# A change to a kernel

A Trainium2 kernel in raw Bass. Each change is traced through the code before it is run; then its result is given, and at the end why.

## The inputs

From the reference program:

~~~python
kernel_name = 'mk_flamingo_gated_d4_seqx_r8_8a6472'
~~~

The reference program's inputs, by name, type and shape:

~~~text
x: float32 [4, 512, 128]
ctx_1024: float32 [4, 77, 128]
mask_BxSxS2_bk0: bool [4, 512, 77]
mask_Bx1x1xS2_bf1: bool [4, 1, 1, 77]
g_xattn: float32 [4]
g_ffn: float32 [4]
L0_xattn_Wq: float32 [128, 128]
L0_xattn_bq: float32 [128]
L0_xattn_Wk: float32 [128, 128]
L0_xattn_bk: float32 [128]
L0_xattn_Wv: float32 [128, 128]
L0_xattn_bv: float32 [128]
L0_xattn_Wo: float32 [128, 128]
L0_xattn_bo: float32 [128]
L0_ffn_router_w: float32 [128, 8]
L0_ffn_router_b: float32 [8]
L0_ffn_expert_w: float32 [8, 128, 128]
L0_ffn_expert_b: float32 [8, 128]
L1_xattn_Wq: float32 [128, 128]
L1_xattn_Wk: float32 [128, 128]
L1_xattn_Wv: float32 [128, 128]
L1_xattn_gq: float32 [128]
L1_xattn_bq: float32 [128]
L1_xattn_gk: float32 [128]
L1_xattn_bk: float32 [128]
L1_xattn_gv: float32 [128]
L1_xattn_bv: float32 [128]
L1_ffn_gate_w: float32 [8, 128]
L1_ffn_wg: float32 [8, 512, 128]
L1_ffn_bg: float32 [8, 512]
L1_ffn_wi: float32 [8, 512, 128]
L1_ffn_bi: float32 [8, 512]
L1_ffn_wo: float32 [8, 128, 512]
L1_ffn_bo: float32 [8, 128]
L2_xattn_Wq: float32 [128, 1024]
L2_xattn_bq: float32 [1024]
L2_xattn_Wk: float32 [128, 1024]
L2_xattn_bk: float32 [1024]
L2_xattn_Wv: float32 [128, 1024]
L2_xattn_bv: float32 [1024]
L2_xattn_Wo: float32 [1024, 128]
L2_xattn_bo: float32 [128]
L2_ffn_g1: float32 [128]
L2_ffn_Wq: float32 [128, 128]
L2_ffn_Wdkv: float32 [128, 64]
L2_ffn_Wuk: float32 [64, 128]
L2_ffn_Wuv: float32 [64, 128]
L2_ffn_Wo: float32 [128, 128]
L2_ffn_g2: float32 [128]
L2_ffn_gate_w: float32 [128, 8]
L2_ffn_w1: float32 [8, 128, 256]
L2_ffn_w2: float32 [8, 256, 128]
L3_xattn_w_q: float32 [128, 128]
L3_xattn_b_q: float32 [128]
L3_xattn_w_k: float32 [128, 128]
L3_xattn_b_k: float32 [128]
L3_xattn_w_v: float32 [128, 128]
L3_xattn_b_v: float32 [128]
L3_xattn_w_o: float32 [128, 128]
L3_xattn_b_o: float32 [128]
L3_ffn_Wp1: float32 [128, 128]
L3_ffn_bp1: float32 [128]
L3_ffn_Wp2: float32 [128, 8]
L3_ffn_bp2: float32 [8]
L3_ffn_W1: float32 [8, 128, 256]
L3_ffn_b1: float32 [8, 256]
L3_ffn_W2: float32 [8, 256, 128]
L3_ffn_b2: float32 [8, 128]
L3_ffn_Wo: float32 [128, 128]
L3_ffn_bo: float32 [128]
~~~

## The kernel

This version passes the check below. Parts that the changes do not touch are left out, as marked.

~~~python
import numpy as np
import concourse.bass as bass
from concourse import mybir
from contextlib import ExitStack
F32 = mybir.dt.float32
BF16 = mybir.dt.bfloat16
F16 = mybir.dt.float16
U8 = mybir.dt.uint8
ALU = mybir.AluOpType
ACT = mybir.ActivationFunctionType
AX = mybir.AxisListType
B, S, D = 4, 512, 128
KEYS = 77
H, HD = 16, 8
HD2 = 64
P = 128
TB = S // P
NT = B * TB
HK = H * KEYS
CK = B * KEYS
NC = -(-HK // P)
# ... lines 22 to 35 left out
X0, F0, X1, F1, X2, MLA, MOE, X3, F3 = range(9)
KV1 = 2
ROUNDS = {X0: 1, F0: 1, X1: 2, F1: 1, X2: 1, MLA: 2, MOE: 1, X3: 1, F3: 1}
TURNED = {X0: 1, F0: 1, X1: 2, F1: 1, X2: 1, MLA: 1, MOE: 1, X3: 1, F3: 1}
# ... lines 40 to 43 left out
X_NEW = {X0: NT, F0: B + NT, X1: NT, F1: B + NT * E, X2: NT, MLA: B, MOE: NT * E, X3: B + NT, F3: B}
XNEW0 = {s: 2 + sum(X_NEW[i] for i in range(s)) for s in range(10)}
LAYER = {X0: 0, X1: 1, X2: 2, X3: 3}
KV_PS0 = {X0: 0, X1: 2, X2: 3, X3: 3 + H}
KV_SB0 = {X0: 0, X2: 2, X3: 2 + H}
FOLD = {X0: 0, X1: 1, X3: 2}
UNIT0 = {F1: 0, MOE: B * E * J1}
# ... lines 51 to 58 left out
def skewed_loop(eng, steps, total, unroll):
    deep = max(lag for _, lag in steps)
    turns = (total - deep) // unroll
    t = 0
    while t < total + deep:
        if t == deep and turns > 1:
            with eng.Fori(0, turns) as g:
                for i in range(unroll):
                    for f, lag in steps:
                        f(Tile(g, unroll, t + i - lag))
            t += turns * unroll
        else:
            for f, lag in steps:
                if 0 <= t - lag < total:
                    f(Tile(None, unroll, t - lag))
            t += 1
# ... lines 75 to 81 left out
GROUPS = {
    "a": [("ident", P), ("hm", H), ("desc", E), ("gates", 8), ("ctxT", CK),
          ("0wq", D), ("0wk", D), ("0wv", D), ("0wo", D), ("0b", 3), ("0bo", D)],
    "b": [("0we", E * D), ("0eb", D), ("0rw", E), ("0rb", E),
          ("1wq", D), ("1wkv", 2 * D), ("1gb", 6), ("1gw", E), ("1bo", D)],
    "c": [("2wqT", 8 * D), ("2wk", 8 * D), ("2wv", 8 * D), ("2wo", 8 * D), ("2b", 24), ("2bo", D), ("2cm", KEYS)],
    "d": [("mwq", D), ("mwd", LAT), ("mwuk", D), ("mwuv", D), ("mwo", D), ("mg", 2), ("mgw", E), ("mcm", P)],
    "e": [("3wq", D), ("3wk", D), ("3wv", D), ("3wo", D), ("3b", 3), ("3bo", D), ("rot", P),
# ... lines 90 to 101 left out
def build(nc, x_in, packed, w_ffn1, w_moe, w_ffn3, rope, mask1, mask3, out):
    ctx = ExitStack()
    with ctx:
# ... lines 105 to 109 left out
        def w(name, rows=P):
            a, n = PLACE[name]
            return W[0:rows, a:a + n]
        x = sb("x", [P, NT, D])
# ... lines 114 to 121 left out
        VBD = sb("VBD", [P, HK])
        att = sb("att", [P, 4, HK])
        PT = sb("PT", [P, 2, NC, P])
        C = sb("C", [P, B * HK])
        U = sb("U", [P, 3 * E * HID1])
        mask_u8 = sb("mask_u8", [P, NT * KEYS], U8)
        mask3_u8 = sb("mask3_u8", [P, CK], U8)
# ... lines 129 to 133 left out
        stats = sb("stats", [P, NT, 6])
        mv = sb("mv", [P, NT, 2])
        ve = sb("ve", [P, NT])
        msq = sb("msq", [P, NT])
        rstd = sb("rstd", [P, NT])
# ... lines 139 to 145 left out
        w_all = sb("w_all", [P, NT, E])
        w_c = sb("w_c", [P, TB, E])
        G3 = sb("G3", [P, 6, B, E])
        hp_s = sb("hp_s", [P, B])
        m4 = sb("m4", [P, B, E])
        r_s = att[:, :, :].rearrange("p a n -> p (a n)")[:, 4096:4096 + S].rearrange("p (i d) -> p i d", d=D)
        att_flat = att[:, :, :].rearrange("p a n -> p (a n)")
        wT_s = att_flat[0:E, 2 * HK:2 * HK + B * S].rearrange("e (i p) -> e i p", p=P)
        wT_c = PT[0:E, 0, 0:TB, :]
        G = att[:, :, :].rearrange("p a n -> p (a n)")[:, 0:12 * NT * E].rearrange("p (k t e) -> p k t e", k=12, e=E)
        xn_at = (xn_s, PT[:, 1, 4:8, :])
        VBD_at = (VBD[:, :], att[:, 2, :])
        mask3_f = att[:, 1, 0:CK]
        kT_s = att[:, 0, 0:CK]
        vT_s = att[:, 0, CK:2 * CK]
        kA_s = att[:, 0, 2 * CK:3 * CK]
        kB_s = att[:, 0, 3 * CK:4 * CK]
        kT2 = att[:, 0:2, :].rearrange("p a n -> p (a n)").rearrange("p (c n) -> p c n", n=CK)
        vT2 = att[:, 2:4, :].rearrange("p a n -> p (a n)").rearrange("p (c n) -> p c n", n=CK)
        VWT = U[:, 4096:4096 + B * HK].rearrange("p (b n) -> p b n", b=B)
        y = U[:, 9100:9100 + NT * D].rearrange("p (t d) -> p t d", d=D)
        cosT = U[:, 11264:11264 + S]
        sinT = U[:, 11264 + S:11264 + 2 * S]
        WG1 = U[:, 0:E * HID1].rearrange("p (e n) -> p e n", e=E)
        WI1 = U[:, E * HID1:2 * E * HID1].rearrange("p (e n) -> p e n", e=E)
        WO1 = U[:, 2 * E * HID1:3 * E * HID1].rearrange("p (e j d) -> p e j d", e=E, d=D)
        bgi = sb("bgi", [P, 2, E, J1])
        W1M = U[:, 0:E * HID2].rearrange("p (e n) -> p e n", e=E)
        W2M = U[:, E * HID2:2 * E * HID2].rearrange("p (e j d) -> p e j d", e=E, d=D)
        W3F = U[:, 4096:4096 + E * SEL].rearrange("p (e n) -> p e n", e=E)
        mneg = C[:, 0:NT * KEYS].rearrange("p (t k) -> p t k", k=KEYS)
        KT = C[:, 0:B * S]
        VP = KBD[:, :, :].rearrange("p b n -> p (b n)")[:, 0:NT * H * PIECES * VE // 2].bitcast(BF16)\
            .rearrange("p (t h c d) -> p t h c d", h=H, c=PIECES, d=VE)
        v_rest = VBD[:, 0:S]
        PH = PT[:, :, :, :].rearrange("p a c n -> p (a c n)").bitcast(F16)\
            .rearrange("p (a l c n) -> p a l c n", a=2, l=2, n=P)
        rope_a, rope_b = PT[:, 0, 0:4, :].rearrange("p c n -> p (c n)"), PT[:, 1, 0:4, :].rearrange("p c n -> p (c n)")
        nb3 = C[:, 0:B * HK // 2].bitcast(BF16).rearrange("p (b n) -> p b n", b=B)
        qh = VBD[:, 0:2 * S].rearrange("p (a n) -> p a n", a=2)
        Pm = att[:, :, :].rearrange("p a n -> p (a n)")[:, 0:2 * TB * S].rearrange("p (a i n) -> p a i n", a=2, i=TB)
        o_s = C[:, B * S:2 * B * S].rearrange("p (t d) -> p t d", d=D)
        c_s = C[:, B * S:2 * B * S]
        R0 = 12 * NT * E
        sg = att_flat[:, R0:R0 + 2 * S].rearrange("p (a n) -> p a n", a=2)
        hh = att_flat[:, R0 + 2 * S:R0 + 4 * S].rearrange("p (a n) -> p a n", a=2)
        sel = att[:, 0:2, 0:SEL]
        wide = PT[:, :, 0:E, :]
        hsum = PT[:, :, E, :]
        ps = ctx.enter_context(nc.psum_tensor("ps", [P, 8, BANK], F32))
# ... lines 196 to 210 left out
        kbd, vbd, vw_ps, vw_sb, vw_bo = map(sem, ("kbd_done", "vbd_done", "vw_ps", "vw_sb", "vw_bo"))
        fold_ps, fold_act, fold_dve = sem("fold_ps"), sem("fold_act"), sem("fold_dve")
        staged, scores, scores_read, rowmax, shifted = map(sem, ("q_staged", "scores", "scores_read", "rowmax", "shifted"))
# ... lines 214 to 226 left out
        stored, scratch_w = sem("stored"), sem("w_staged")
        CREDITS = [(turned, 1), (turned_sb, 1), (vw_ps, 2), (vw_sb, 1), (e0_ps, 2), (e0_read, 2), (e0_summed, 2), (gated, 2), (down_ps, 2),
                   (m_expd, 4), (m_probsT, 3), (m_normed, 1), (m_summed, 1), (m_scores, 8), (m_probsT_ps, 6), (m_attn, 2),
                   (x_new, 2), (scores, 2), (scores_read, 1), (shifted, 1), (expd, 2), (probs, 2), (probsT_ps, 6),
                   (probsT, 3), (attn_out, 2)]
        def tiles_before(s):
            return LAYER[s] * NT
        def wait(eng, sm, value):
# ... lines 235 to 240 stand in the diff
            return bass.ds(b * TB + i, n)
        def cols(b, n=S):
            return bass.ds(b * n, n)
        def batch(t, b):
            v = t[:, bass.ds(b, 1)]
            return v.rearrange("p b n -> p (b n)") if len(v.shape) == 3 else v.rearrange("p b c n -> p (b c n)")
        def heads(a):
            return a.rearrange("p (h k) -> p h k", k=KEYS)
# ... lines 249 to 257 left out
        def starts(eng, s):
            if s > X0:
# ... lines 260 to 262 left out
        def _(sp):
# ... lines 264 to 279 left out
            sp.wait_ge(x_new, XNEW0[X2])
# ... lines 281 to 290 left out
        def _(pe):
            mm = pe.matmul
            ident = w("ident")
            pe.wait_ge(ld["a"], 16)
            def turn(nth, rounds, rows=P, s=None, b=0):
# ... lines 296 to 299 left out
                for i in range(TB):
                    t = pe.transpose(ps[:, bank, i * rows:(i + 1) * rows], xn_at[nth % 2][0:rows, i, :],
                                     ident[0:rows, 0:rows])
# ... lines 303 to 316 left out
            def route(s, b, weight):
                turned_copied(s, b)
                for i in range(TB):
                    t = mm(ps[:, 6, (b * TB + i) * E:(b * TB + i + 1) * E],
                           FT[:, (b * TB + i) * P:(b * TB + i + 1) * P], weight, start=True, stop=True)
                t.then_inc(router_ps, 1)
            def weighted_bias(n, rows):
                pe.wait_ge(w_ready, n + 1)
                for b in range(B):
                    for i in range(TB):
                        t = pe.transpose(ps[0:E, 2 + b, i * P:(i + 1) * P], w_all[:, b * TB + i, :], ident)
                    t.then_inc(wT_ps, 1)
                for b in range(B):
                    pe.wait_ge(wT_sb, n * B + b + 1)
                    for i in range(TB):
                        t = mm(ps[:, 2 + b, i * D:(i + 1) * D], wT_s[:, b * TB + i, :], rows, start=True, stop=True)
                    t.then_inc(wb_ps, 1)
            def fold_values(s, wo, b):
                n = FOLD[s] * B + b
                pe.wait_ge(vbd, n + 1)
# ... lines 337 to 343 stand in the diff
                starts(pe, s)
                if s in (X0, X3):
                    l = LAYER[s]
                    pe.wait_ge(ld["a" if s == X0 else "e"], 16)
                    mm(ps[:, 0, 0:CK], w(f"{l}wk"), w("ctxT"), start=True, stop=True).then_inc(kv_ps, 1)
                    mm(ps[:, 1, 0:CK], w(f"{l}wv"), w("ctxT"), start=True, stop=True).then_inc(kv_ps, 1)
                    pe.wait_ge(kv_sb, KV_SB0[s] + 2)
# ... lines 351 to 358 stand in the diff
                               w("ctxT")[:, b * KEYS:(b + 1) * KEYS], w("1wkv"), start=True, stop=True)
# ... lines 360 to 367 stand in the diff
                        if u >= 6:
                            pe.wait_ge(kv_sb, KV_SB0[X2] + u - 5)
                        wt = w("2wk") if u % 2 == 0 else w("2wv")
                        c = u // 2
                        mm(ps[:, u % 6, 0:CK], wt[:, c * D:(c + 1) * D], w("ctxT"), start=True, stop=True)\
                            .then_inc(kv_ps, 1)
                    pe.wait_ge(kv_sb, KV_SB0[X2] + H)
                    for u in range(3 * H):
# ... lines 376 to 380 left out
                        lhs = (w("2wqT")[rows, c * D:(c + 1) * D],
                               w("2b")[rows, c:c + 1].to_broadcast([HD2, P]),
                               w("2wo")[rows, c * D:(c + 1) * D])[k]
                        rhs = (kT2, kT2, vT2)[k][rows, c, :]
                        mm(ps[:, u % 6, 0:CK], lhs, rhs, start=True, stop=True).then_inc(fold_ps, 1)
                    pe.wait_ge(fold_act, 3 * H // 2)
                    pe.wait_ge(fold_dve, 3 * H // 2)
                    for b in range(B):
                        if b >= 2:
                            pe.wait_ge(fold_act, 3 * H // 2 + b - 1)
                        for c in range(NC):
                            m = P if c < NC - 1 else LAST
                            k = 3 * (b % 2) + c // 4
                            t = pe.transpose(ps[0:m, k, (c % 4) * D:(c % 4 + 1) * D], VWT[:, b, c * P:c * P + m],
                                             ident)
                        t.then_inc(fold_ps, 1)
            def cross(s):
                n0 = tiles_before(s)
                def score(t):
                    pe.wait_ge(staged, t.n + n0 + 1)
                    if s in (X1, X2):
                        pe.wait_ge(scores_read, t.n + (LAYER[s] - 1) * NT + 1)
                    else:
                        pe.wait_ge(shifted, t.n + n0 + 1)
                    causal = s == X2 and t.k % TB == 0
                    for c in range(3):
                        a, z = c * BANK, min((c + 1) * BANK, HK)
                        m = mm(flat[:, a:z], qs[:, t.slot(2), :], batch(KBD, t.group)[:, a:z],
                               start=True, stop=not (causal or s == X3))
                        if causal:
                            m = mm(flat[:, a:z], identb[:, :], cmaskb[:, a:z], start=False, stop=True)
                        if s == X3:
                            m = mm(flat[:, a:z], identb[:, :], batch(nb3, t.group)[:, a:z], start=False, stop=True)
# ... lines 414 to 419 stand in the diff
                            m = P if c < NC - 1 else LAST
# ... lines 421 to 427 stand in the diff
                        for c in range(4 * k, min(4 * k + 4, NC)):
                            m = P if c < NC - 1 else LAST
                            q = mm(ps[:, 6 + t.slot(2), 0:D], PT[0:m, t.slot(2), c, :],
                                   batch(VW, t.group)[0:m, c * D:(c + 1) * D], start=(c == 0), stop=(c == NC - 1))
                    q.then_inc(attn_out, 1)
                if s != X2:
# ... lines 434 to 446 stand in the diff
                bias = 1 if s == F1 else 0
                per = E * TB + bias
                x0 = XNEW0[s]
                pe.wait_ge(x_new, x0)
                def chunk(c):
                    def up(u):
                        e, j = divmod(u, J)
                        if s == F1:
# ... lines 455 to 457 left out
                        t = mm(ps[:, u % 2, :], wg[:, e, j * P:(j + 1) * P], FT[:, cols(c)], start=True, stop=True)
                        if wi is not None:
                            t = mm(ps[:, 2 + u % 2, :], wi[:, e, j * P:(j + 1) * P], FT[:, cols(c)],
                                   start=True, stop=True)
                        t.then_inc(up_ps, 1)
                    def down(u):
# ... lines 464 to 470 left out
                        for i in range(TB):
                            t = mm(ps[:, 4 + e % 2, i * D:(i + 1) * D], hh[:, u % 2, i * P:(i + 1) * P], wo[:, e, j, :],
# ... lines 473 to 475 left out
                    for u in range(1, units):
                        up(u)
                        if s == F1 and u == 1:
                            pe.wait_ge(scratch_w, c + 1)
                            for i in range(TB):
                                t = pe.transpose(ps[0:E, 6, i * P:(i + 1) * P], w_c[:, i, :], ident)
                            t.then_inc(wT_ps, 1)
                        down(u - 1)
                        if s == F1 and u == 2:
                            pe.wait_ge(wT_sb, c + B + 1)
                            for i in range(TB):
                                t = mm(ps[:, 7, i * D:(i + 1) * D], wT_c[:, i, :], w("1bo", E), start=True, stop=True)
                            t.then_inc(wb_ps, 1)
                    down(units - 1)
                with pe.Fori(0, B) as c:
                    chunk(c)
            keys_values(X0)
            def q0(b):
# ... lines 494 to 501 stand in the diff
            weighted_bias(0, w("0eb", E))
            def experts0(t):
                pe.wait_ge(e0_staged, t.n + 1)
                pe.wait_ge(e0_read, t.n + 1)
                for c in range(2):
                    m = mm(ps[:, 6 * t.slot(2) + c, :], qs[:, t.slot(2), :], w("0we")[:, c * BANK:(c + 1) * BANK],
                           start=True, stop=True)
                m.then_inc(e0_ps, 1)
            skewed_loop(pe, [(experts0, 0)], NT, TB)
            keys_values(X1)
            def q1(b):
                turned_copied(X1, b)
                for i in range(TB):
# ... lines 515 to 521 stand in the diff
            cross(X1)
            prepare(F1, lambda b: route(F1, b, w("1gw")))
            pe.wait_ge(ld["f1"], 16)
            experts(F1, J1, WG1, WI1, WO1)
            keys_values(X2)
            prepare(X2, None)
            cross(X2)
            pe.wait_ge(ld["d"], 16)
            def latents(b):
                turned_copied(MLA, b)
                mm(ps[:, 6, :], w("mwq"), xnT_s[:, :], start=True, stop=True).then_inc(mla_ps, 1)
                mm(ps[0:LAT, 5, :], w("mwd"), xnT_s[:, :], start=True, stop=True).then_inc(mla_ps, 1)
            prepare(MLA, latents)
            for b in range(B):
                pe.wait_ge(mla_sb, b * 2 + 2)
                for i in range(TB):
                    t = mm(ps[:, b, i * D:(i + 1) * D], c_s[0:LAT, b * S + i * P:b * S + (i + 1) * P], w("mwuv", LAT),
# ... lines 539 to 543 left out
                mm(ps[:, 4 + 2 * (b % 2), :], w("mwuk", LAT), c_s[0:LAT, b * S:(b + 1) * S], start=True, stop=True)\
# ... lines 545 to 549 left out
            def score(t):
# ... lines 551 to 553 left out
                for i in range(TB):
                    pe.wait_ge(m_expd, n * 4 + i + 1)
                    z = (i + 1) * P
                    mm(ps[:, i, i * P:z], identb[:, :], diagb[:, :], start=True, stop=False, skip_group_check=True)
                    mm(ps[:, i, 0:z], qh[:, t.slot(2), i * P:(i + 1) * P], KT[:, bass.ds(b * S, z)], start=False, stop=True,
                       skip_group_check=True).then_inc(m_scores, 1)
            def turn_probs(t):
                n = t.n
                for k in range(3):
                    pe.wait_ge(m_probsT, n * 3 + k + 1)
                    for c in range(4 * k, min(4 * k + 4, len(BLOCKS))):
# ... lines 565 to 567 left out
                        q = pe.transpose(ps[:, 4 + k, (c % 4) * P:(c % 4 + 1) * P],
                                         Pm[:, t.slot(2), i, j * P:(j + 1) * P], ident)
                    q.then_inc(m_probsT_ps, 1)
            def weigh(t):
# ... lines 572 to 574 left out
                for c, (i, j) in enumerate(BLOCKS):
                    if c % 4 == 0:
                        pe.wait_ge(m_probsT, n * 3 + c // 4 + 4)
                    for half in range(2):
                        q = mm(ps[:, 7, i * PIECES * VE:(i + 1) * PIECES * VE], PH[:, t.slot(2), half, c, :],
                               values_of(b, j, h), start=(j == 0 and half == 0), stop=(j == i and half == 1))
                q.then_inc(m_attn, 1)
            skewed_loop(pe, [(score, 0), (turn_probs, 1), (weigh, 2)], B * H, 2)
            pe.wait_ge(m_normed, B * H + 1)
            for b in range(B):
                for i in range(TB):
                    t = pe.transpose(ps[:, b, i * P:(i + 1) * P], o_s[:, b * TB + i, :], ident)
                t.then_inc(ot_ps, 1)
            for b in range(B):
                pe.wait_ge(ot_sb, b + 1)
                for i in range(TB):
                    t = mm(ps[:, 4 + b, i * D:(i + 1) * D], oT_s[b % 2][:, i * P:(i + 1) * P], w("mwo"),
                           start=True, stop=True)
                t.then_inc(yo_ps, 1)
            prepare(MOE, lambda b: route(MOE, b, w("mgw")))
            pe.wait_ge(ld["moe"], 16)
            experts(MOE, J2, W1M, None, W2M)
            keys_values(X3)
            def q3(b):
                turned_copied(X3, b)
                mm(ps[:, 6, :], w("3wq"), xnT_s[:, :], start=True, stop=True).then_inc(q_ps, 1)
                pe.wait_ge(q_sb, b + B + 1)
                if b >= 3:
# ... lines 603 to 610 stand in the diff
            mm(ps[:, 6, 0:B], w("wp1"), FT[:, S - 1:B * S:S], start=True, stop=True).then_inc(pol, 1)
            pe.wait_ge(pol_sb, 1)
            for b in range(B):
                t = mm(ps[:, 7, b * E:(b + 1) * E], hp_s[:, b:b + 1].to_broadcast([P, P]), w("wp2"),
                       start=True, stop=True)
            t.then_inc(pol, 1)
            def ffn3(t):
                sl = t.slot(2)
                pe.wait_ge(sel_done, t.n + 1)
                for f in range(J2):
                    mm(ps[:, f, :], sel[:, sl, f * P:(f + 1) * P], FT[:, cols(t.n)], start=True, stop=True)\
                        .then_inc(h3_ps, 1)
                for f in range(J2):
                    pe.wait_ge(h3_sb, t.n * J2 + f + 1)
                    a = HID2 + J2 + f * D
                    m = mm(ps[:, 2, :], sel[:, sl, a:a + D], hh[:, f, :], start=(f == 0), stop=(f == J2 - 1))
# ... lines 627 to 629 left out
                for i in range(TB):
                    m = mm(ps[:, 3, i * D:(i + 1) * D], r_s[:, i, :], w("3fwo"), start=True, stop=True)
                m.then_inc(o3_ps, 1)
            skewed_loop(pe, [(ffn3, 0)], B, 2)
        @block.scalar
        def _(act):
# ... lines 636 to 638 left out
            def turned_copy(s, b, k, copies):
                act.wait_ge(turned, TURN0[s] + k * B + b + 2)
                for dst, scale, bias in copies:
                    if bias is not None:
                        t = go(dst, ps[:, turn_bank(s, b), :], ACT.Identity, scale=scale, bias=bias)
                    elif scale is not None:
                        t = go(dst, ps[:, turn_bank(s, b), :], ACT.Copy, scale=scale)
                    else:
                        t = go(dst, ps[:, turn_bank(s, b), :], ACT.Copy)
                t.then_inc(turned_sb, 1)
            def copy_vw(b, k0):
                vw = VW[:, b, :, :].rearrange("p c n -> p (c n)")
                go(vw[:, 0:4 * D], ps[:, k0, :], ACT.Copy)
                go(vw[:, 4 * D:8 * D], ps[:, k0 + 1, :], ACT.Copy)
                go(vw[:, 8 * D:9 * D], ps[:, k0 + 2, 0:D], ACT.Copy)
                return go(vw[0:LAST, 9 * D:10 * D], ps[0:LAST, k0 + 2, D:2 * D], ACT.Copy)
# ... lines 655 to 661 stand in the diff
                    b_ = w(f"{LAYER[s]}b")
                    act.wait_ge(ld["a" if s == X0 else "e"], 16)
                    act.wait_ge(kv_ps, KV_PS0[s] + 1)
# ... lines 665 to 672 stand in the diff
                    for r, dst in enumerate((kT_s, vT_s)):
# ... lines 674 to 681 stand in the diff
                        c = u // 2
                        act.wait_ge(kv_ps, KV_PS0[X2] + u + 1)
                        k = 8 if u % 2 == 0 else 16
                        go((kT2 if u % 2 == 0 else vT2)[:, c, :], ps[:, u % 6, 0:CK], ACT.Identity,
                           bias=w("2b")[:, k + c:k + c + 1]).then_inc(kv_sb, 1)
                    for u in range(0, 3 * H, 2):
                        act.wait_ge(fold_ps, u + 1)
                        go(folded(u), ps[:, u % 6, 0:CK].rearrange("p (b k) -> p b k", k=KEYS), ACT.Copy)\
                            .then_inc(fold_act, 1)
                    for b in range(B):
                        act.wait_ge(fold_ps, 3 * H + b + 1)
                        copy_vw(b, 3 * (b % 2)).then_inc(fold_act, 1)
            def cross(s, scale):
                n0 = tiles_before(s)
                def stage(t):
                    act.wait_ge(scores, t.n + n0 + 1)
                    go(qs[:, t.slot(2), :], FT[:, bass.ds(t.n * P, P)], ACT.Copy).then_inc(staged, 1)
                def exponent(t):
                    act.wait_ge(shifted, t.n + n0 + 2)
                    act.wait_ge(probsT_ps, t.n * 3 + 3 * n0 + 3)
                    go(att[:, 2 + t.slot(2), :], att[:, t.slot(2), :], ACT.Exp, scale=scale).then_inc(expd, 1)
                def evacuate(t):
                    act.wait_ge(attn_out, t.n + n0 + 1)
                    for k in range(3):
                        act.wait_ge(probsT_ps, t.n * 3 + 3 * n0 + k + 7)
                        if k < 2:
                            go(PT[:, t.slot(2), 4 * k:4 * k + 4, :].rearrange("p c n -> p (c n)"), ps[:, 3 + k, :],
                               ACT.Copy).then_inc(probsT, 1)
# ... lines 710 to 716 stand in the diff
            def copy_wT(n):
                for b in range(B):
                    act.wait_ge(wT_ps, n * B + b + 1)
                    go(wT_s[:, b * TB:(b + 1) * TB, :].rearrange("e i p -> e (i p)"), ps[0:E, 2 + b, :], ACT.Copy)\
                        .then_inc(wT_sb, 1)
            def hidden(s, J, dst):
                units = E * J
                u0 = UNIT0[s]
# ... lines 725 to 731 left out
                        if s == F1:
                            act.wait_ge(gated, c * units + u0 + u + 1)
                            go(dst[:, u % 2, :], ps[:, u % 2, :], ACT.Silu, bias=bgi[:, 0, e, j:j + 1]).then_inc(silu, 1)
                        else:
                            act.wait_ge(down_ps, c * units + u0 + u + 1)
                            go(dst[:, u % 2, :], ps[:, u % 2, :], ACT.Silu).then_inc(silu, 1)
            keys_values(X0)
            for b in range(B):
# ... lines 740 to 747 stand in the diff
            for b in range(B):
                turned_copy(F0, b, 0, [(FT[:, cols(b)], None, None)])
            gate_exp(0, 3, G[:, 1, :, :], G[:, 2, :, :])
            copy_wT(0)
            def stage0(t):
                act.wait_ge(e0_ps, t.n + 1)
                go(qs[:, t.slot(2), :], FT[:, bass.ds(t.n * P, P)], ACT.Copy).then_inc(e0_staged, 1)
            act.wait_ge(turned_sb, TURN0[F0] + B + 1)
            skewed_loop(act, [(stage0, 0)], NT, TB)
# ... lines 757 to 763 stand in the diff
            act.wait_ge(turned_sb, TURN0[X1] + 2 * B + 1)
            cross(X1, 1.0)
            starts(act, F1)
            for b in range(B):
                turned_copy(F1, b, 0, [(FT[:, cols(b)], None, None)])
            gate_exp(1, TOP1 + 12, G[:, 10, :, 0:1], G[:, 11, :, 0:1])
            act.wait_ge(ld["bgi"], 16)
            hidden(F1, J1, sg)
            keys_values(X2)
            for b in range(B):
                turned_copy(X2, b, 0, [(FT[:, cols(b)], None, None)])
            act.wait_ge(turned_sb, TURN0[X2] + B + 1)
            cross(X2, HD2 ** -0.5)
# ... lines 777 to 809 left out
            skewed_loop(act, [(first_exponents, 0), (high_half, 1), (last_exponent, 0)], B * H, 2)
# ... lines 811 to 814 left out
                go(oT_s[b % 2][:, :], ps[:, b, :], ACT.Copy).then_inc(ot_sb, 1)
            starts(act, MOE)
            for b in range(B):
                turned_copy(MOE, b, 0, [(FT[:, cols(b)], w("mg")[:, 1:2], None)])
            gate_exp(2, TOP1 + TOP2 + 12, G[:, 10, :, 0:1], G[:, 11, :, 0:1])
            hidden(MOE, J2, hh)
            keys_values(X3)
            for b in range(B):
# ... lines 823 to 830 stand in the diff
            for b in range(B):
                turned_copy(F3, b, 0, [(FT[:, cols(b)], None, None)])
            act.wait_ge(pol, 1)
            go(hp_s[:, :], ps[:, 6, 0:B], ACT.Gelu, bias=w("bp1")).then_inc(pol_sb, 1)
            def gelu3(t):
                sl = t.slot(2)
                wait(act, r3_ps, t.n)
                for f in range(J2):
# ... lines 839 to 844 left out
            skewed_loop(act, [(gelu3, 0)], B, 2)
        @block.gpsimd
        def _(pool):
# ... lines 848 to 854 left out
            def roots(s, k=0):
                for b in range(B):
                    root(ROUND0[s] + k * B + b, b)
            def block_values(s, b):
                pool.wait_ge(vw_ps, b + FOLD[s] * B + 1)
                tt(heads(VBD_at[b % 2]), vT_s[:, b * KEYS:(b + 1) * KEYS].unsqueeze(1).to_broadcast([P, H, KEYS]),
                   over_keys(w("hm")), ALU.mult).then_inc(vbd, 1)
            def values_and_roots(s):
                starts(pool, s)
                if s == X1:
                    for r in range(KV1):
                        root(ROUND0[X1] - KV1 + r, r)
# ... lines 867 to 876 stand in the diff
                def normalize(t):
                    pool.wait_ge(recip, t.n + n0 + 1)
                    p = heads(att[:, 2 + t.slot(2), :])
                    tt(p, p, over_keys(ri[:, t.slot(2), :]), ALU.mult).then_inc(probs, 1)
                skewed_loop(pool, [(normalize, 0)], NT, TB)
            pool.wait_ge(ld["a"], 16)
            values_and_roots(X0)
            cross(X0)
            pool.wait_ge(ld["m1"], 16)
            pool.tensor_scalar(C[:, 0:NT * KEYS], mask_u8[:, :], 1.0e9, -1.0e9, ALU.mult, ALU.add).then_inc(mneg_set, 1)
            roots(F0)
            values_and_roots(X1)
            roots(X1, 1)
            cross(X1)
            roots(F1)
            roots(X2)
            cross(X2)
# ... lines 894 to 896 left out
            roots(MLA)
            roots(MLA, 1)
            pool.wait_ge(mla_sb, 3 * B)
            pool.wait_ge(v_split, B)
            def head_queries(t):
                b, h = batch_and_head(t)
                pool.wait_ge(m_scores, t.n * 4 + 4)
                tt(qh[:, t.slot(2), :], FT[:, cols(b)], w("hm")[:, bass.ds(h, 1)].to_broadcast([P, S]), ALU.mult)\
# ... lines 905 to 917 stand in the diff
        @block.vector
        def _(dve):
            v = nc.vector
            tt, ts, stt = v.tensor_tensor, v.tensor_scalar, v.scalar_tensor_tensor
            def moments(n, src, b, rms=None, rows=P):
                for i in range(TB):
                    v.bn_stats(stats[0:rows, b * TB + i, :], src(i)).then_inc(s_stats, 1)
                dve.wait_ge(s_stats, TB * (n + 1))
# ... lines 926 to 963 left out
            def block_keys(s):
                starts(dve, s)
                dst = KBD[:, :, :].rearrange("p b (h k) -> p b h k", k=KEYS)
                if s == X1:
                    dve.wait_ge(turned_sb, TURN0[X1])
                elif s == X0:
                    dve.wait_ge(kv_sb, 1)
                for b in range(B):
# ... lines 972 to 978 stand in the diff
                    dve.wait_ge(vw_sb, (FOLD[s] + 1) * B + 1)
                tt(VW[:, :, 0, :], VW[:, :, 0, :], w(f"{LAYER[s]}bo").unsqueeze(1).to_broadcast([P, B, D]), ALU.add)\
                    .then_inc(vw_bo, 1)
            def cross(s):
                n0 = tiles_before(s)
                def shift(t):
                    a = heads(att[:, t.slot(2), :])
                    dve.wait_ge(scores, t.n + n0 + 3)
# ... lines 987 to 991 left out
                    if s == X2:
                        tt(att[:, t.slot(2), :], flat[:, 0:HK], batch(C[:, :].rearrange("p (b n) -> p b n", b=B), t.group), ALU.add)\
                            .then_inc(scores_read, 1)
                    if s in (X1, X2):
                        src = a
                        dve.wait_ge(scores_read, t.n + (LAYER[s] - 1) * NT + 2)
# ... lines 998 to 1000 left out
                def total(t):
                    dve.wait_ge(expd, t.n + n0 + 3)
                    v.tensor_reduce(rs[:, t.slot(2), :], heads(att[:, 2 + t.slot(2), :]), AX.X, ALU.add)\
                        .then_inc(rowsum, 1)
                    dve.wait_ge(rowsum, t.n + n0 + 1)
                    dve.wait_ge(probs, t.n + n0 + 1)
                    v.reciprocal(ri[:, t.slot(2), :], rs[:, t.slot(2), :]).then_inc(recip, 1)
                def update(t):
                    dve.wait_ge(attn_out, t.n + n0 + 3)
# ... lines 1010 to 1016 stand in the diff
                one = lambda k: G[:, 3, :, k:k + 1]
                wide_ = lambda a: a.to_broadcast([P, NT, E])
                desc = w("desc").unsqueeze(1).to_broadcast([P, NT, E])
                lg = ps[:, 6, 0:NT * E].rearrange("p (i e) -> p i e", e=E)
                dve.wait_ge(router_ps, (n + 1) * B)
                def first_largest(src, k, m, m2):
                    c.link(v.tensor_reduce(one(m), src, AX.X, ALU.max))
                    c.link(tt(g(k), src, wide_(one(m)), ALU.subtract))
# ... lines 1025 to 1028 left out
                if s == F0:
                    c.link(tt(g(0), lg, w("0rb").unsqueeze(1).to_broadcast([P, NT, E]), ALU.add))
# ... lines 1031 to 1068 left out
            def experts(s, J, acc):
# ... lines 1070 to 1075 left out
                dve.wait_ge(w_ready, 3 if s == MOE else 2)
# ... lines 1077 to 1098 left out
                    for e in range(E):
                        for j in range(J):
                            if s == F1:
                                gate_unit(e * J + j)
                            if j == 0 and e > 0:
                                add_expert(e - 1)
                    add_expert(E - 1)
            dve.wait_ge(ld["a"], 16)
            v.tensor_copy(identb[:, :], w("ident")).then_inc(bf_done, 1)
# ... lines 1108 to 1114 stand in the diff
            dve.wait_ge(ld["b"], 16)
            norm_x(F0)
            gate(F0, 0, 0, tg[:, 4:5])
            add_weighted_bias(0)
            def weigh_experts(t):
                dve.wait_ge(e0_ps, t.n + 3)
                dve.wait_ge(e0_summed, t.n + 1)
                ys = flat[:, 6 * BANK * t.slot(2):(6 * t.slot(2) + 2) * BANK].rearrange("p (e d) -> p e d", d=D)
                wt = w_all[:, bass.ds(t.n, 1), :].rearrange("p t e -> p (t e)").unsqueeze(2).to_broadcast([P, E, D])
# ... lines 1124 to 1134 left out
            skewed_loop(dve, [(weigh_experts, 0), (sum_experts, 1), (add_experts, 2)], NT, TB)
# ... lines 1136 to 1158 left out
            starts(dve, X2)
            for b in range(B):
                moments(ROUND0[X2] + b, rows_of(x, b), b)
            dve.wait_ge(ld["c"], 16)
            for u in range(1, 3 * H, 2):
                dve.wait_ge(fold_ps, u + 1)
                v.tensor_copy(folded(u), ps[:, u % 6, 0:CK].rearrange("p (b k) -> p b k", k=KEYS)).then_inc(fold_dve, 1)
            dve.wait_ge(ld["d"], 16)
            v.tensor_copy(heads(cmaskb[:, :]), w("2cm").unsqueeze(1).to_broadcast([P, H, KEYS])).then_inc(bf_done, 1)
# ... lines 1168 to 1174 stand in the diff
            n0 = ROUND0[MLA]
            for b in range(B):
                moments(n0 + b, rows_of(x, b), b)
            for b in range(B):
                normed(n0 + b, None, rows_of(x, b), rows_of(y, b), b)
            dve.wait_ge(s_xn, TB * (n0 + B))
            norm_y(MLA, n0 + B, 0)
            c = Chain(dve, v_chain)
# ... lines 1183 to 1217 left out
            skewed_loop(dve, [(divide, 3), (maxima, 0), (low_half, 1)], B * H, 2)
# ... lines 1219 to 1222 left out
            starts(dve, MOE)
            norm_y(MOE, ROUND0[MOE], B)
            gate(MOE, 2, TOP1 + TOP2, None)
            experts(MOE, J2, y)
            starts(dve, X3)
# ... lines 1228 to 1230 left out
            dve.wait_ge(kv_ps, KV_PS0[X3] + 3)
# ... lines 1232 to 1236 left out
            c.link(tt(perb(kB_s), perb(ps[:, 2, 0:CK]), table(sinT), ALU.mult))
# ... lines 1238 to 1241 left out
                stt(xb, yb, tg[:, 6:7], xb, ALU.mult, ALU.add).then_inc(x_new, 1)
            dve.wait_ge(x_new, XNEW0[X3] + B)
            norm_x(X3)
            block_keys(X3)
            c = Chain(dve, rope_chain)
            for b in range(B):
                dve.wait_ge(rot_ps, b + 1)
                c.link(tt(rope_a, FT[:, cols(b)], cosT, ALU.mult))
# ... lines 1250 to 1256 stand in the diff
            dve.wait_ge(y_set, 1)
            for b in range(B):
                moments(ROUND0[F3] + b, rows_of(x, b), b)
            for b in range(B):
                dve.wait_ge(y_set, max(b, 1))
                nth = TURN0[F3] + b
                normed(ROUND0[F3] + b, nth, rows_of(x, b), xn_of(nth), b)
                dve.wait_ge(s_xn, TB * (ROUND0[F3] + b + 1))
# ... lines 1265 to 1297 left out
            skewed_loop(dve, [(select, 0), (finish, 1)], B, 2)
# ... lines 1299 to 1308 left out
def _pack(i):
    f = np.float32
    ident = np.eye(P, dtype=f)
# ... lines 1312 to 1318 left out
    v = {
        "ident": ident,
# ... lines 1321 to 1323 left out
        "ctxT": i["ctx_1024"].reshape(CK, D).T,
        "0wq": i["L0_xattn_Wq"].T, "0wk": i["L0_xattn_Wk"].T, "0wv": i["L0_xattn_Wv"].T, "0wo": i["L0_xattn_Wo"].T,
# ... lines 1326 to 1332 left out
        "2wqT": two(i["L2_xattn_Wq"].T), "2wk": i["L2_xattn_Wk"], "2wv": i["L2_xattn_Wv"], "2wo": two(i["L2_xattn_Wo"]),
# ... lines 1334 to 1338 left out
        "3wq": i["L3_xattn_w_q"], "3wk": i["L3_xattn_w_k"], "3wv": i["L3_xattn_w_v"], "3wo": i["L3_xattn_w_o"],
# ... lines 1340 to 1354 left out
def kernel(**inputs):
# ... lines 1356 to 1366 left out
    arrays = {
# ... lines 1368 to 1377 left out
        "mask3": np.ascontiguousarray(np.broadcast_to(i["mask_Bx1x1xS2_bf1"].reshape(1, CK), (P, CK))).view(np.uint8),
# ... lines 1379 to 1388 left out
~~~

## The check

Each version is built for the chip and then run in the instruction-level simulator with its race detector on. The run must end, and the outputs must be finite and agree with the reference within bounds. A version can fail by a data race, a semaphore race, a deadlock, NaN or inf, wrong values, a read of memory that it has not written, or a refusal by the build. The simulator fills memory that was never written with NaN and refuses most reads of bytes that still belong to an earlier tile.

## Change 1, to the kernel above

~~~diff
--- before.py
+++ after.py
@@ -235,6 +235,8 @@
             if isinstance(value, int) and value <= 0:
                 return
             eng.wait_ge(sm, value)
+        def fold_bank(s, b):
+            return 3 if s in (X0, X3) and b >= 2 else 0
         def turn_bank(s, b):
             return 5 if s in (X0, F0, F1, MOE) and b % 2 == 1 else 7
         def tok(b, i, n=1):
@@ -337,7 +339,7 @@
                 pe.wait_ge(vw_sb, n + 1)
                 for c in range(NC):
                     m = P if c < NC - 1 else LAST
-                    t = mm(ps[0:m, c // 4, (c % 4) * D:(c % 4 + 1) * D], VBD_at[b % 2][:, c * P:c * P + m], wo,
+                    t = mm(ps[0:m, fold_bank(s, b) + c // 4, (c % 4) * D:(c % 4 + 1) * D], VBD_at[b % 2][:, c * P:c * P + m], wo,
                            start=True, stop=True)
                 t.then_inc(vw_ps, 1)
             def keys_values(s):
@@ -351,8 +353,7 @@
                     if s == X3:
                         mm(ps[:, 2, 0:CK], w("rot"), kT_s, start=True, stop=True).then_inc(kv_ps, 1)
                         pe.wait_ge(kv_chain, 3)
-                    for b in range(2):
-                        fold_values(s, w(f"{l}wo"), b)
+                    fold_values(s, w(f"{l}wo"), 0)
                 elif s == X1:
                     for b in range(B):
                         t = mm(ps[0:KEYS, b // 2, (b % 2) * 2 * D:(b % 2 + 1) * 2 * D],
@@ -360,8 +361,7 @@
                     t.then_inc(kv_ps, 1)
                     for r in range(KV1):
                         turn(TURN0[X1] - KV1 + r, ROUND0[X1] - KV1 + r + 1, rows=KEYS)
-                    for b in range(2):
-                        fold_values(s, ident, b)
+                    fold_values(s, ident, 0)
                 else:
                     pe.wait_ge(ld["c"], 16)
                     for u in range(H):
@@ -414,6 +414,8 @@
                     m.then_inc(scores, 1)
                 def turn_probs(t):
                     pe.wait_ge(probs, t.n + n0 + 3)
+                    if isinstance(t.n, int) and t.n == 0 and s in (X0, X3):
+                        pe.wait_ge(vw_sb, (FOLD[s] + 1) * B + 1)
                     for k in range(3):
                         pe.wait_ge(probsT, t.n * 3 + 3 * n0 + k + 1)
                         for c in range(4 * k, min(4 * k + 4, NC)):
@@ -421,7 +423,12 @@
                             q = pe.transpose(ps[0:m, 3 + k, (c % 4) * P:(c % 4 + 1) * P],
                                              att[:, 2 + t.slot(2), c * P:c * P + m], ident)
                         q.then_inc(probsT_ps, 1)
+                def late_fold(t):
+                    if s in (X0, X3) and isinstance(t.n, int) and t.n + 2 < B:
+                        fold_values(s, w(f"{LAYER[s]}wo"), t.n + 2)
                 def product(t):
+                    if isinstance(t.n, int) and t.n == 0 and s in (X0, X3):
+                        pe.wait_ge(vw_bo, {X0: 1, X3: 3}[s])
                     pe.wait_ge(x_new, t.n + XNEW0[s] + (B if s == X3 else 0) - 1)
                     for k in range(3):
                         pe.wait_ge(probsT, t.n * 3 + 3 * n0 + k + 4)
@@ -434,13 +441,15 @@
                     pe.wait_ge(kbd, FOLD[s] + 1)
                 if s == X1:
                     pe.wait_ge(vw_sb, (FOLD[s] + 1) * B + 1)
+                elif s == X2:
+                    pe.wait_ge(vw_bo, 2)
                 else:
-                    pe.wait_ge(vw_bo, {X0: 1, X2: 2, X3: 3}[s])
+                    pe.wait_ge(vw_sb, FOLD[s] * B + 3)
                 if s == X2:
                     pe.wait_ge(bf_done, 3)
                 if s == X3:
                     pe.wait_ge(nb_set, 1)
-                skewed_loop(pe, [(score, 0), (product, 3), (turn_probs, 2)], NT, TB)
+                skewed_loop(pe, [(score, 0), (late_fold, 0), (product, 3), (turn_probs, 2)], NT, TB)
             def experts(s, J, wg, wi, wo):
                 units = E * J
                 u0 = UNIT0[s]
@@ -494,8 +503,7 @@
                 turned_copied(X0, b)
                 mm(ps[:, 6, :], w("0wq"), xnT_s[:, :], start=True, stop=True).then_inc(q_ps, 1)
             prepare(X0, q0)
-            for b in range(2, B):
-                fold_values(X0, w("0wo"), b)
+            fold_values(X0, w("0wo"), 1)
             cross(X0)
             pe.wait_ge(ld["b"], 16)
             prepare(F0, lambda b: route(F0, b, w("0rw")))
@@ -515,7 +523,7 @@
                     t = mm(ps[:, 3 + b, i * D:(i + 1) * D], xnT_s[:, i * P:(i + 1) * P], w("1wq"), start=True, stop=True)
                 t.then_inc(q_ps, 1)
             prepare(X1, q1)
-            for b in range(2, B):
+            for b in range(1, B):
                 fold_values(X1, ident, b)
             for b in range(B):
                 turn(TURN0[X1] + B + b, ROUND0[X1] + B + b + 1)
@@ -603,8 +611,7 @@
                     pe.wait_ge(roped, b - 2)
                 mm(ps[:, 3 + b % 3, :], w("rot"), FT[:, b * S:(b + 1) * S], start=True, stop=True).then_inc(rot_ps, 1)
             prepare(X3, q3)
-            for b in range(2, B):
-                fold_values(X3, w("3wo"), b)
+            fold_values(X3, w("3wo"), 1)
             cross(X3)
             prepare(F3, None)
             pe.wait_ge(turned_sb, TURN0[F3] + B + 1)
@@ -655,7 +662,7 @@
             def fold_values(s, b):
                 n = b + FOLD[s] * B
                 act.wait_ge(vw_ps, n + 3)
-                copy_vw(b, 0).then_inc(vw_sb, 1)
+                copy_vw(b, fold_bank(s, b)).then_inc(vw_sb, 1)
             def keys_values(s):
                 starts(act, s)
                 if s in (X0, X3):
@@ -665,8 +672,7 @@
                     go(kT_s, ps[:, 0, 0:CK], ACT.Identity, bias=b_[:, 1:2]).then_inc(kv_sb, 1)
                     act.wait_ge(kv_ps, KV_PS0[s] + 2)
                     go(vT_s, ps[:, 1, 0:CK], ACT.Identity, bias=b_[:, 2:3]).then_inc(kv_sb, 1)
-                    for b in range(2):
-                        fold_values(s, b)
+                    fold_values(s, 0)
                 elif s == X1:
                     act.wait_ge(ld["b"], 16)
                     gb = w("1gb")
@@ -674,8 +680,7 @@
                         act.wait_ge(turned, TURN0[X1] - KV1 + r + 2)
                         go(dst, ps[:, 7, 0:CK], ACT.Identity, scale=gb[:, 2 + 2 * r:3 + 2 * r],
                            bias=gb[:, 3 + 2 * r:4 + 2 * r]).then_inc(turned_sb, 1)
-                    for b in range(2):
-                        fold_values(s, b)
+                    fold_values(s, 0)
                 else:
                     act.wait_ge(ld["c"], 16)
                     for u in range(H):
@@ -710,7 +715,10 @@
                         else:
                             go(PT[:, t.slot(2), 8, :], ps[:, 5, 0:P], ACT.Copy)
                             go(PT[0:LAST, t.slot(2), 9, :], ps[0:LAST, 5, P:2 * P], ACT.Copy).then_inc(probsT, 1)
-                skewed_loop(act, [(stage, 0), (evacuate, 3), (exponent, 1)], NT, TB)
+                def late_fold(t):
+                    if s in (X0, X3) and isinstance(t.n, int) and t.n + 2 < B:
+                        fold_values(s, t.n + 2)
+                skewed_loop(act, [(stage, 0), (evacuate, 3), (exponent, 1), (late_fold, 0)], NT, TB)
             def gate_exp(n, chain, src, dst):
                 act.wait_ge(gate_chain, chain)
                 go(dst, src, ACT.Exp).then_inc(exp_gate, 1)
@@ -740,8 +748,7 @@
                 turned_copy(X0, b, 0, [(xnT_s[:, :], None, None)])
                 act.wait_ge(q_ps, b + 1)
                 go(FT[:, cols(b)], ps[:, 6, :], ACT.Identity, bias=w("0b")[:, 0:1]).then_inc(q_sb, 1)
-            for b in range(2, B):
-                fold_values(X0, b)
+            fold_values(X0, 1)
             act.wait_ge(q_sb, B)
             cross(X0, HD ** -0.5)
             starts(act, F0)
@@ -757,7 +764,7 @@
             keys_values(X1)
             for b in range(B):
                 turned_copy(X1, b, 0, [(xnT_s[:, :], None, None)])
-            for b in range(2, B):
+            for b in range(1, B):
                 fold_values(X1, b)
             for b in range(B):
                 turned_copy(X1, b, 1, [(FT[:, cols(b)], w("1gb")[:, 0:1], w("1gb")[:, 1:2])])
@@ -823,8 +830,7 @@
                 turned_copy(X3, b, 0, [(xnT_s[:, :], None, None)])
                 act.wait_ge(q_ps, b + 2 * B + 1)
                 go(FT[:, cols(b)], ps[:, 6, :], ACT.Identity, bias=w("3b")[:, 0:1]).then_inc(q_sb, 1)
-            for b in range(2, B):
-                fold_values(X3, b)
+            fold_values(X3, 1)
             act.wait_ge(roped, B)
             cross(X3, HD ** -0.5)
             starts(act, F3)
@@ -867,10 +873,9 @@
                     pool.wait_ge(turned_sb, TURN0[X1] + 1)
                 else:
                     pool.wait_ge(kv_sb, KV_SB0[s] + 2)
-                for b in range(2):
-                    block_values(s, b)
+                block_values(s, 0)
                 roots(s)
-                for b in range(2, B):
+                for b in range(1, B):
                     block_values(s, b)
             def cross(s):
                 n0 = tiles_before(s)
@@ -905,13 +910,13 @@
                     .then_inc(head_q, 1)
             skewed_loop(pool, [(head_queries, 0)], B * H, 2)
             starts(pool, MOE)
+            roots(MOE)
             pool.wait_ge(ld["m3"], 16)
             for b in range(B):
                 t = pool.tensor_scalar(heads(nb3[:, b, :]),
                                        mask3_u8[:, b * KEYS:(b + 1) * KEYS].unsqueeze(1).to_broadcast([P, H, KEYS]),
                                        -NEG, NEG, ALU.mult, ALU.add)
             t.then_inc(nb_set, 1)
-            roots(MOE)
             values_and_roots(X3)
             cross(X3)
             roots(F3)
@@ -972,7 +977,7 @@
                     t = tt(dst[:, b], kT_s[:, b * KEYS:(b + 1) * KEYS].unsqueeze(1).to_broadcast([P, H, KEYS]),
                            over_keys(w("hm")), ALU.mult)
                 t.then_inc(kbd, 1)
-            def add_output_bias(s, n):
+            def add_output_bias(s):
                 if s == X2:
                     dve.wait_ge(fold_act, 3 * H // 2 + B)
                 else:
@@ -1010,7 +1015,10 @@
                     xt = x[:, bass.ds(t.n, 1), :].rearrange("p t d -> p (t d)")
                     stt(xt, ps[:, 6 + t.slot(2), 0:D], tg[:, LAYER[s]:LAYER[s] + 1], xt, ALU.mult, ALU.add)\
                         .then_inc(x_new, 1)
-                skewed_loop(dve, [(shift, 0), (total, 1), (update, 3)], NT, TB)
+                def late_bias(t):
+                    if s in (X0, X3) and isinstance(t.n, int) and t.n == 1:
+                        add_output_bias(s)
+                skewed_loop(dve, [(shift, 0), (total, 1), (late_bias, 1), (update, 3)], NT, TB)
             def gate(s, n, base, tanh):
                 c = Chain(dve, gate_chain, base)
                 g = lambda k: G[:, k, :, :]
@@ -1108,7 +1116,6 @@
             dve.wait_ge(ld["x"], 16)
             norm_x(X0)
             block_keys(X0)
-            add_output_bias(X0, 1)
             dve.wait_ge(tanh_done, 1)
             cross(X0)
             starts(dve, F0)
@@ -1168,7 +1175,7 @@
             v.tensor_copy(diagb[:, :], w("mcm")).then_inc(bf_done, 1)
             for b in range(B):
                 normed(ROUND0[X2] + b, TURN0[X2] + b, rows_of(x, b), xn_of(TURN0[X2] + b), b)
-            add_output_bias(X2, 2)
+            add_output_bias(X2)
             dve.wait_ge(fold_dve, 3 * H // 2)
             cross(X2)
             starts(dve, MLA)
@@ -1250,7 +1257,6 @@
                 c.link(tt(rope_b, ps[:, 3 + b % 3, :], sinT, ALU.mult))
                 tt(FT[:, cols(b)], rope_a, rope_b, ALU.add).then_inc(roped, 1)
                 dve.wait_ge(roped, b + 1)
-            add_output_bias(X3, 3)
             cross(X3)
             starts(dve, F3)
             ts(bo3[:, :], w("3fbo"), 0.3, None, ALU.mult).then_inc(y_set, 1)
~~~

### Trace

**Step 1. Hunks in order.**
- `fold_bank(s, b)` is new: it gives 3 for X0/X3 with b ≥ 2, else 0.
- PE `fold_values` writes PSUM banks `fold_bank + c // 4`, so banks 0..2 or 3..5.
- PE `keys_values` X0/X3 and X1 now issue fold 0 only.
- PE `turn_probs` gets a wait on `vw_sb` at tile 0. `late_fold` is new and does folds 2 and 3 at tiles 0 and 1. `product` waits on `vw_bo` at tile 0.
- The PE `cross` entry for X0/X3 waits `vw_sb >= FOLD*B + 3` in place of `vw_bo`. The step list gains `(late_fold, 0)`.
- PE issues fold 1 after `prepare` for X0/X3, and folds 1..3 for X1.
- ACT `copy_vw` takes the bank, and its copies move in the same way. `late_fold` is last in its step list.
- Pool does block 0, then roots, then blocks 1..3. `roots(MOE)` moves ahead of the `nb3` writes.
- DVE `add_output_bias` loses an argument. For X0/X3 it moves into `late_bias`.

**Step 2. Values at the X0 entry.** The credits are `vw_ps` 2 and `vw_sb` 1. Folds 0 and 1 bring `vw_ps` to 4, and their copies bring `vw_sb` to 3. PE's entry wait is `vw_sb >= 0 + 3`, so PE enters once copies 0 and 1 have completed. Blocks 2 and 3 on Pool wait `vw_ps >= 3` and `vw_ps >= 4`, so block 3 may only start after fold 1. The entry wait does not cover `vbd` 3 or 4.

**Step 3. Can the loops stall on the new folds?** The steps with t < 3 run in plain Python.
- t=0: PE runs score(0), then fold 2 (`vbd >= 3`, `vw_sb >= 3`). ACT runs stage(0), whose `scores >= 1` is met by credit, then late_fold(0) with `vw_ps >= 5`, which fold 2 gives.
- t=1: PE score(1) needs `staged >= 2` and `shifted >= 2`. ACT stage(1) gives the first and DVE shift(0) the second. Fold 3 then needs `vbd >= 4` and `vw_sb >= 4`, and copy 2 gives the latter. ACT runs exponent(0), then late_fold(1) with `vw_ps >= 6`.
- t=2: DVE runs shift(2), total(1), then `late_bias` for tile 1, which waits `vw_sb >= 5`. ACT has made that copy at t=1. PE turn_probs(0) waits the same value.
- t=3: PE product(0) waits `vw_bo >= 1`, which the t=2 bias supplies.
No cycle shows in these lines.

**Step 4. PSUM banks.** Scores use `flat`, read and written over three banks of 512 (0..2 by the code's ranges). Fold 2 goes to banks 3..5, where the probability transposes go later. turn_probs(0) first waits `vw_sb >= 5`, so both copies out of banks 3..5 are complete before the first transpose. Fold 3 waits `vw_sb >= 4`, so copy 2 has left those banks. Is the bias add after all VW copies? It waits for 5, which is credit 1 plus four copies, so VW is whole. The PSUM part holds.

**Step 5. Where does the operand of fold 3 live?** `VBD_at = (VBD[:, :], att[:, 2, :])`, so b=3 uses index 1, that is `att[:, 2, :]`. Pool writes it in block_values(3), and PE reads it in late_fold(1), slice by slice through `VBD_at[b % 2][:, c * P:c * P + m]`.
Who else touches row 2 of `att` in this window? ACT does:
`go(att[:, 2 + t.slot(2), :], att[:, t.slot(2), :], ACT.Exp, scale=scale)`.
Tile 0 has slot 0, so exponent(0) overwrites all 1232 columns of `att[:, 2, :]`.
Its waits are `shifted >= 2` (credit 1 plus shift(0)) and `probsT_ps >= 3` (credit 6, already met). Neither speaks of fold 3 or of block 3.

**Step 6. Could an indirect order exist?** On ACT the t=1 order is stage(1), exponent(0), late_fold(1), so ACT's wait for fold 3 (`vw_ps >= 6`) stands behind the exponent. ACT's earlier late_fold(0) waits `vw_ps >= 5`, which proves fold 2 only.
Could shift(0), whose lines 987 to 991 are left out, wait for fold 3? PE issues fold 3 after score(1), and score(1) waits `shifted >= 2`, which shift(0) produces. Such a wait would be a cycle, so shift(0) cannot follow fold 3. The exponent's write and PE's read therefore have no order at all. The Trainium skill's page "Trainium Architecture — The Big Picture" says that engines run in parallel and are ordered only through semaphores, so an unsynchronised access to shared memory is a hazard. In time they are also close: shift(0) releases both score(1) with fold 3 behind it and exponent(0).
In the earlier code the printed entry wait on `vw_bo` came after all four copies, so fold 3 had finished before score(0), and with it exponent(0). The change removes that order.

**Step 7. A second look at the same `att` rows.** `vT_s = att[:, 0, CK:2 * CK]` lies in row 0, and block_values(2) and (3) on Pool read it. DVE shift(0) works on `a = heads(att[:, t.slot(2), :])`, row 0 for tile 0; its write line is left out, but exponent(0) reads its result from that row. What holds shift(0) back from Pool's block 3? Its printed wait is `scores >= 3`, given by score(0), and score(0) follows `vw_sb >= 3`. Block 3 is released by fold 1's `vw_ps` 4, and nothing printed makes score(0) wait for `vbd` 4. This is a further likely unordered pair. It rests partly on left-out lines, while step 5 stands on printed ones.

**Step 8. Pool against ACT on row 2.** Block 3's write of `att[:, 2, :]` is also unordered with exponent(0), since ACT never waits on `vbd` and its wait for fold 3 (`vw_ps >= 6`) stands behind the exponent. For X3 the constants shift but the pairs are the same.

**Step 9. Remaining places.** Fold 2 uses `VBD[:, :]`. Block 2 waits for fold 0, so its reuse is ordered. In X3, `qh` and `v_rest` share VBD, but they belong to MLA, before `starts(pool, MOE)`. In X1 all the folds stay before cross, which waits `vw_sb >= (FOLD + 1) * B + 1`, so its row 2 operand is safe. Moving `roots(MOE)` ahead of the `nb3` writes changes only the order on Pool, after `starts(pool, MOE)`. The `vw_bo` values 1, 2 and 3 keep their order X0, X2, X3.

**Step 10. Weighing.** There is no deadlock on the printed lines, and no operand becomes illegal. The first fault met is in X0's cross: exponent(0) on ACT writes `att[:, 2, :]` while PE's fold 3 may still be reading it as the block-diagonal values. It is unordered on every schedule, with a probable companion on row 0. Wrong values could follow, but the race detector should speak first. The forecast is a data race.

Verdict before the run: it fails with a data race (chance of passing: 4 in 100).

### Result

The version failed with a data race.

~~~text
RaceCondition: Single-core race (core 0)
WRITE(att) without proper synchronization with prior op READ(att) which is Pool instruction #13, but this WRITE is only synchronized with Pool instructions through #12.
Prior Instruction I-5535 :  PL TensorTensor wait:S[vw_ps]>=3 out=[dt.float32@VBD_set:[[1232, 128], [1, 1232]]] in=[dt.float32@att_set+462:[[4928, 128], [0, 16], [1, 77]], dt.float32@W_set+128:[[9016, 128], [1, 16], [0, 77]]] op=AluOpType.mult  update:S[vbd_done]++1
Current Instruction I-5892 : DVE TensorTensor wait:S[rowmax]>=1 out=[dt.float32@att_set:[[4928, 128], [1, 1232]]] in=[dt.float32@ps_set:[[4096, 128], [1, 1232]], dt.float32@mx_set:[[32, 128], [1, 16], [0, 77]]] op=AluOpType.subtract  update:S[shifted]++1
~~~

## Trying a fix

Step 7's pair: Pool's read at `att_set+462` (308 + 2 * 77) is block 2; DVE's is shift(0). PE's entry must await all blocks. Step 5's pair needs `late_fold` before `exponent`. Also, product(0) has lag 3, so it runs inside `Fori` and likely skips `vw_bo`; turn_probs(0) can wait.

~~~diff
--- before.py
+++ after.py
@@ -417,4 +417,5 @@
                     if isinstance(t.n, int) and t.n == 0 and s in (X0, X3):
                         pe.wait_ge(vw_sb, (FOLD[s] + 1) * B + 1)
+                        pe.wait_ge(vw_bo, {X0: 1, X3: 3}[s])
                     for k in range(3):
                         pe.wait_ge(probsT, t.n * 3 + 3 * n0 + k + 1)
@@ -428,6 +429,4 @@
                         fold_values(s, w(f"{LAYER[s]}wo"), t.n + 2)
                 def product(t):
-                    if isinstance(t.n, int) and t.n == 0 and s in (X0, X3):
-                        pe.wait_ge(vw_bo, {X0: 1, X3: 3}[s])
                     pe.wait_ge(x_new, t.n + XNEW0[s] + (B if s == X3 else 0) - 1)
                     for k in range(3):
@@ -446,4 +445,5 @@
                 else:
                     pe.wait_ge(vw_sb, FOLD[s] * B + 3)
+                    pe.wait_ge(vbd, (FOLD[s] + 1) * B)
                 if s == X2:
                     pe.wait_ge(bf_done, 3)
@@ -719,5 +719,5 @@
                     if s in (X0, X3) and isinstance(t.n, int) and t.n + 2 < B:
                         fold_values(s, t.n + 2)
-                skewed_loop(act, [(stage, 0), (evacuate, 3), (exponent, 1), (late_fold, 0)], NT, TB)
+                skewed_loop(act, [(stage, 0), (evacuate, 3), (late_fold, 0), (exponent, 1)], NT, TB)
             def gate_exp(n, chain, src, dst):
                 act.wait_ge(gate_chain, chain)
~~~

Score(0) now follows all four blocks, so shift(0) does too; exponent(0) follows copy 3 and hence fold 3. Blocks 2 and 3 need only folds 0 and 1, and fold 3 needs only stage(1), shift(0) and copy 2, so no cycle shows. The bias at t=2 needs score(2) and exponent(1), not turn_probs(0), which can therefore wait for `vw_bo`. Left-out lines of X1 and X3 are the remaining risk; a pass is likely. Chance of passing: 80 in 100.

The patched version passed the check.

The pass confirms that the patched version runs to the end without a reported race; it was not run on a chip, and no hunk was tested alone. The patch cures the fault. It gives up the overlap of score(0) with blocks 2 and 3, and of exponent(0) with fold 3. "PE's entry must await all blocks" is too strong: DVE could wait on `vbd` before shift(0). "Need only folds 0 and 1" omits `roots(s)`, which Pool runs before block 1.

## Why change 1 failed

The old entry wait on `vw_bo` stood behind all four VW copies, hence behind all four folds and blocks. It protected both aliased rows of `att`. The new one waits for copies 0 and 1, and that chain reaches block 1 only.

The code gives a chip no order either, and the Trainium skill's architecture overview calls unsynced access to shared memory a real hazard.

The trace in hindsight. The forecast of a data race was right. Step 2 decided it: the new entry wait "does not cover `vbd` 3 or 4". Step 7 then reached shift(0) writing row 0 against Pool's reads of `vT_s`, resting partly on the left-out write line of shift; the message settles that doubt.

Step 7 tested the order for block 3 only, though it named block_values(2) as a reader. The reported block is 2.

Step 10 is false in "The first fault met is in X0's cross: exponent(0) on ACT writes `att[:, 2, :]`"; the first reported is DVE's shift(0) on row 0. The row 2 pairs of steps 5 and 8 follow from the printed waits, but no message names them. The patched version orders both, since late_fold(1) now stands before exponent(0) on ACT.

Step 3 is very likely false in "t=3: PE product(0) waits `vw_bo >= 1`", and step 1 says the same of `product`. At t = 3 `skewed_loop` is already inside `eng.Fori`, because `deep` is 3 and `turns` is (16 - 3) // 4 = 3. There product(0) gets `Tile(g, unroll, ...)`. The class is left out, but its `t.n` is likely not a plain int, so the guard `isinstance(t.n, int)` drops the wait. The patched version has the wait in turn_probs(0), which runs at t = 2 in plain Python. No message names this gap.

To carry over. When work is moved past an entry wait into a pipelined loop, list every buffer it reads or writes, including those of helper work on other engines, and check that the loop's first write to each aliased row is ordered, directly or through other waits, after the last such access.
